# A change to a kernel

A Trainium2 kernel in raw Bass. Each change is traced through the code before it is run; then its result is given, and at the end why.

## The inputs

From the reference program:

~~~python
kernel_name = 'mk_decoder_preln_d1_seqx_r2_47ac77'
~~~

The reference program's inputs, by name, type and shape:

~~~text
x: float32 [16, 224, 512]
ctx_1024: float32 [16, 750, 512]
mask_1x1xSxS2_fk1: float32 [1, 1, 224, 750]
L0_attn_norm_w: float32 [512]
L0_attn_W_in: float32 [512, 2048]
L0_attn_conv_w: float32 [1024, 4]
L0_attn_conv_b: float32 [1024]
L0_attn_W_x: float32 [1024, 96]
L0_attn_W_dt: float32 [64, 1024]
L0_attn_b_dt: float32 [1024]
L0_attn_A_log: float32 [1024, 16]
L0_attn_D: float32 [1024]
L0_attn_W_out: float32 [1024, 512]
L0_xattn_Wq: float32 [512, 512]
L0_xattn_bq: float32 [512]
L0_xattn_Wk: float32 [512, 512]
L0_xattn_bk: float32 [512]
L0_xattn_Wv: float32 [512, 512]
L0_xattn_bv: float32 [512]
L0_xattn_Wo: float32 [512, 512]
L0_xattn_bo: float32 [512]
L0_ffn_w1: float32 [2048, 512]
L0_ffn_b1: float32 [2048]
L0_ffn_w2: float32 [512, 2048]
L0_ffn_b2: float32 [512]
~~~

## The kernel

This version passes the check below. Parts that the changes do not touch are left out, as marked.

~~~python
from contextlib import ExitStack
import numpy as np
import concourse.bass as bass
from concourse import mybir
P = 128
F32 = mybir.dt.float32
F32R = mybir.dt.float32r
ALU = mybir.AluOpType
ACT = mybir.ActivationFunctionType
AX_X = mybir.AxisListType.X
BANK = 512
EPS = 1e-5
NEG_INF_SCALE = -1e9
LOG1P_SMALL = 2.0 ** -8
class Memory:
    def __init__(self, nc, stack, prefix):
        self.nc, self.stack, self.prefix = nc, stack, prefix
    def sbuf(self, name, shape, dtype=F32):
        return self.stack.enter_context(self.nc.sbuf_tensor(self.prefix + name, shape, dtype))
# ... lines 20 to 22 left out
    def inside(self, name, shape, start, dtype=F32):
        return self.nc.alloc_sbuf_tensor_at(self.prefix + name, shape, dtype, offset=start)
# ... lines 25 to 33 left out
class Steps:
    def __init__(self, engine, sem):
        self.engine, self.sem, self.count = engine, sem, 0
    def after(self, instruction):
        instruction.then_inc(self.sem, 1)
        self.count += 1
    def settle(self):
        self.engine.wait_ge(self.sem, self.count)
class Shared:
    def __init__(self, mem, D, F):
        start = mem.arena("shared", [P, D // P, F])
        row = 4 * F
        def parts(name, first):
            return [mem.inside(f"{name}_{n}", [P, D // P, D], start + (first + r) * row, F32R)
                    for n, r in (("hi", 1), ("lo", 0))]
        self.w_in = [mem.inside(f"w_in{i}", [P, D // P, 2 * P], start + i * row // 2) for i in range(3)]
# ... lines 50 to 55 stand in the diff
    engine = steps.engine
    steps.after(engine.tensor_tensor(tmp, guess, guess, ALU.mult))
    steps.settle()
    steps.after(engine.tensor_tensor(tmp, tmp, value, ALU.mult))
    steps.settle()
    steps.after(engine.tensor_scalar(tmp, tmp, -0.5, 1.5, ALU.mult, ALU.add))
    steps.settle()
    return engine.tensor_tensor(out, tmp, guess, ALU.mult)
def mamba_phase(nc, t, x1_dram, bc_dram, du_dram, v_dram, mv1, wsum, shared):
    B, L, D = t["x"].shape
    TT = L // 2
    KD = D // P
    DI = t["W_out"].shape[0]
    M = DI // P
# ... lines 70 to 74 left out
    TAPS = t["conv_w"].shape[1]
    DA = 2
    RING = 8
    REPS = 3
    PAIRS = M // 2
    SLOTS = G4 * M
# ... lines 81 to 87 left out
    WINS = len(shared.w_in)
    KC = 125
    CHUNKS = t["ctxT"].shape[2] // KC
# ... lines 91 to 93 left out
    with ExitStack() as stack:
        mem = Memory(nc, stack, "a_")
        w_in, wv, ctx, v_out = shared.w_in, shared.wv, shared.ctx, shared.v_out
# ... lines 97 to 104 left out
        ident = mem.sbuf("ident", [P, P])
# ... lines 106 to 119 left out
        hT = mem.sbuf("hT", [P, KD, L])
# ... lines 121 to 135 left out
        S = mem.semaphores(
            "weights", "w_out_in", "w_in0", "w_in1", "w_in2", "wk_in", "wv_in", "ctx0", "ctx1",
            "v_ps", "v", "v_out0", "v_out1",
            "xin0", "xin1", "xin2", "xin3", "xout0", "xout1", "xout2", "xout3", "piece", "bc_stored",
            "bc0", "bc1", "du_out", "rep0", "rep1", "rep2",
            "a_exp", "const", "log_small", "squares", "guess", "gain", "h", "res", "hT_ps", "hT", "x_ps", "z_ps",
# ... lines 142 to 158 left out
        def rows(buffer):
# ... lines 160 to 162 left out
        def tensor_program():
            freed = [None] * BANKS
            turn = [0]
            def take_bank(unit, sem, value):
# ... lines 167 to 192 left out
            def project(b, name, pair):
                pe.wait_ge(S["hT"], 2 * (b + 1))
                unit = in_unit(b, name, pair)
                pe.wait_ge(S[f"w_in{unit % WINS}"], 16 * (unit // WINS + 1))
# ... lines 197 to 259 left out
        def scalar_program():
            steps = Steps(act, S["act_step"])
            def decays(g):
# ... lines 263 to 269 left out
                for q in range(Q):
                    e = act.activation(rows(states[:, g % DA, :])[:, q, 1:ROW], rep[tile % REPS][:, j, 0, :], ACT.Exp,
                                       scale=a_neg[:, g % SLOTS, q:q + 1])
                e.then_inc(S["dA"], 1)
            def guess_rsqrt(b):
# ... lines 275 to 277 left out
                act.activation(guess[:], guess[:], ACT.Exp, scale=-0.5).then_inc(S["guess"], 1)
            def normalise(b):
# ... lines 280 to 282 left out
                for i in range(2):
                    act.activation(h[:, i, :], xt[b % XS][:, i, :], ACT.Identity, scale=rsqrt[:, 1, i:i + 1],
                                   bias=gain[:, 0, i:i + 1]).then_inc(S["h"], 1)
                act.wait_ge(S["h"], 2 * (b + 1))
                for i in range(2):
                    e = act.activation(xt[b % XS][:, i, :], xt[b % XS][:, i, :], ACT.Identity, scale=gain[:, 1, i:i + 1],
                                       bias=gain[:, 2, i:i + 1])
                e.then_inc(S["res"], 1)
            def keep_hT(b):
                if b:
                    act.wait_ge(S["z_ps"], PAIRS * b)
                for half in range(2):
                    act.wait_ge(S["hT_ps"], 2 * b + half + 1)
# ... lines 296 to 299 left out
                    e.then_inc(S["hT"], 1)
            def keep_v(b, c):
# ... lines 302 to 305 left out
                act.activation(v_out[n % 2][0:KC, :], work[0:KC, bank_of["v", b, c], :], ACT.Copy).then_inc(S["v"], 1)
            def last_tap(b, pair):
                bank = bank_of["x", b, pair]
                act.wait_ge(S["x_ps"], PAIRS * b + pair + 1)
                if b:
                    act.wait_ge(S["dt"], b)
                for j in range(2):
                    m = 2 * pair + j
                    tap = act.activation(conv[:, m, :], work[:, bank, j * L:(j + 1) * L], ACT.Identity,
                                         scale=conv_w[:, m, TAPS - 1:TAPS], bias=conv_b[:, m:m + 1])
                tap.then_inc(S["tap"], 1)
            def keep_z(b, pair):
                bank = bank_of["z", b, pair]
                act.wait_ge(S["z_ps"], PAIRS * b + pair + 1)
                if b >= ZS:
                    act.wait_ge(S["gated"], b - ZS + 1)
                act.activation(zs[b % ZS][:, 2 * pair:2 * pair + 2, :],
                               work[:, bank, 0:2 * L].rearrange("p (j l) -> p j l", j=2),
                               ACT.Copy).then_inc(S["z"], 1)
            def silus_x(b):
                act.wait_ge(S["conv"], PAIRS * (b + 1))
# ... lines 327 to 344 left out
            def softplus_parts(b, pair):
                n = PAIRS * b + pair
                cols = slice(2 * pair, 2 * pair + 2)
# ... lines 348 to 355 left out
                act.activation(view, conv[:, cols, :], ACT.Square, scale=3.0 ** -0.5,
                               bias=series_bias[:]).then_inc(S["square"], 1)
            def softplus_log(b, pair):
                n = PAIRS * b + pair
                cols = slice(2 * pair, 2 * pair + 2)
# ... lines 361 to 419 left out
        def vector_program():
# ... lines 421 to 445 left out
            def softplus_series(b, pair):
                cols = slice(2 * pair, 2 * pair + 2)
# ... lines 448 to 455 left out
            def scan_states(g):
# ... lines 457 to 461 left out
                dve.tensor_tensor_scan(state if g % G4 else whole, state, whole, 0.0, ALU.mult,
                                       ALU.add).then_inc(S["scan"], 1)
# ... lines 464 to 470 left out
            def add_y(turn_of):
# ... lines 472 to 475 left out
                dve.tensor_tensor(dst, dst, yps[:, 0:2 * L].rearrange("p (j l) -> p j l", j=2),
                                  ALU.add).then_inc(S["y"], 1)
            def add_residual(b, i):
                bank = bank_of["o", b, i]
                dve.wait_ge(S["o_ps"], 2 * b + i + 1)
                dve.wait_ge(S["res"], b + 1)
                dve.tensor_tensor(xt[b % XS][:, i, :], xt[b % XS][:, i, :], work[0:TT, bank, :],
                                  ALU.add).then_inc(S["sum"], 1)
# ... lines 484 to 487 left out
            def split_hi():
                dve.wait_ge(S["wk_in"], 16)
                dve.tensor_copy(shared.k[0][:], shared.raw_k[:]).then_inc(S["kv_hi"], 1)
# ... lines 491 to 522 left out
        def gpsimd_program():
            steps = Steps(pool, S["pool_step"])
            def squares_of(b):
# ... lines 526 to 530 left out
                pool.tensor_scalar(squares[:, 1, :], mv[:, :, 1], 1.0 + EPS, EPS * EPS, ALU.mult,
                                   ALU.add).then_inc(S["squares"], 1)
            def gains(b):
                pool.wait_ge(S["guess"], b + 1)
                pool.wait_ge(S["squares"], b + 1)
                if b:
                    pool.wait_ge(S["res"], b)
# ... lines 538 to 542 left out
            def inputs(g):
# ... lines 544 to 548 left out
                if g >= RING:
                    pool.wait_ge(S["y_ps"], (g - RING) // G4 + 1)
# ... lines 551 to 557 left out
            def softplus_sum(b):
                pool.wait_ge(S["part"], PAIRS * (b + 1))
                pool.wait_ge(S["log_part"], PAIRS * (b + 1))
                pool.tensor_tensor(dt, dt, conv[:], ALU.add).then_inc(S["dt"], 1)
# ... lines 562 to 566 left out
            def gate(b):
                pool.wait_ge(S["y"], PAIRS * (b + 1))
# ... lines 569 to 596 left out
        def sync_program():
# ... lines 598 to 636 left out
            def load_wk():
                for n in range(CHUNKS * B - 2, CHUNKS * B):
                    sp.wait_ge(S[f"v_out{n % 2}"], 16 * (n // 2 + 1))
                sp.dma_start(shared.raw_k[:], t["Wk"].rearrange("(k p) d -> p k d", p=P)).then_inc(S["wk_in"], 16)
            def load_w_in(b, name, pair):
                unit = in_unit(b, name, pair)
                if unit >= WINS:
                    before = unit - WINS
                    sp.wait_ge(S["z_ps" if before % 2 else "x_ps"], before // 2 + 1)
                first = 2 * pair * P + (DI if name == "z" else 0)
                sp.dma_start(w_in[unit % WINS][:],
                             t["W_in"].rearrange("(k p) m -> p k m", p=P)[:, :, first:first + 2 * P]
                             ).then_inc(S[f"w_in{unit % WINS}"], 16)
            def load_ctx(n):
                if n >= 2:
                    sp.wait_ge(S["v_ps"], 2 * (n - 1))
                b, first = n // (CHUNKS // 2), n % (CHUNKS // 2) * 2 * KC
# ... lines 654 to 656 left out
            def store_v(b, c):
                n = CHUNKS * b + c
                sp.wait_ge(S["v"], n + 1)
                sp.dma_start(v_dram[b, c * KC:(c + 1) * KC, :], v_out[n % 2][0:KC, :]).then_inc(S[f"v_out{n % 2}"], 16)
# ... lines 661 to 703 left out
def rstd_of_rows(act, steps, mem, S, mv, rstd):
    dve = steps.engine
    rows, tiles, _ = mv.shape
    var_eps, guess, tmp = (mem.sbuf(n, [rows, tiles]) for n in ("row_var", "row_guess", "row_tmp"))
    dve.tensor_scalar(var_eps[:], mv[:, :, 1], EPS, None, ALU.add).then_inc(S["row_var"], 1)
# ... lines 709 to 711 left out
    act.activation(guess[:], guess[:], ACT.Exp, scale=-0.5).then_inc(S["row_guess"], 1)
    dve.wait_ge(S["row_guess"], 1)
    newton_rsqrt(steps, rstd[:], guess[:], var_eps[:], tmp[:]).then_inc(S["rstd"], 1)
def attention_phase(nc, t, x1_dram, x2_dram, v_dram, mv_dram, mv1, mv2, shared):
    B, D, KEYS = t["ctxT"].shape
    L = x1_dram.shape[1]
    TT = L // 2
    KD = D // P
    HEADS = 16
    DH = D // HEADS
    GROUP = P // DH
    GROUPS = HEADS // GROUP
    SLOTS = HEADS
    KC = 125
    CHUNKS = KEYS // KC
    HALF = KEYS // 2
# ... lines 728 to 734 stand in the diff
    assert KC * CHUNKS == KEYS and CHUNKS % 2 == 0 and 2 * L <= BANK and HPAD <= BANK
    pe, act, dve, pool, sp = nc.tensor, nc.scalar, nc.vector, nc.gpsimd, nc.sync
    with ExitStack() as stack:
        mem = Memory(nc, stack, "b_")
        wk = shared.k
        wq = mem.sbuf("wq", [P, KD, D])
        wo = mem.sbuf("wo", [P, KD, D])
        bq = mem.sbuf("bq", [P, KD])
        bk = mem.sbuf("bk", [P, KD])
        bv = mem.sbuf("bv", [P, KD])
        bv_wide = mem.sbuf("bv_wide", [P, KD, TT])
        bo = mem.sbuf("bo", [P, D])
# ... lines 747 to 769 stand in the diff
        tps = mem.psum("tps", [P, 2, BANK])
        ups = mem.psum("ups", [P, 2, BANK])
# ... lines 772 to 790 stand in the diff
            def take_bank(unit, sem, value):
                bank = bank_of[unit] = count[0] % 2
                count[0] += 1
                if freed[bank] is not None:
                    pe.wait_ge(*freed[bank])
                freed[bank] = (S[sem], value)
                return bank
            def signal(unit, instruction):
                unit_of[unit] = unit_of.get("last", 0) + 1
                unit_of["last"] = unit_of[unit]
                instruction.then_inc(S["unit"], 1)
            def transpose_h(b, part):
                bank = take_bank(("hT", b, part), "hT", 2 * b + part + 1)
                pe.wait_ge(S["ln"], b + 1)
                for k2 in range(2):
                    for i in range(2):
                        mm = pe.transpose(ups[:, bank, k2 * L + i * TT:k2 * L + (i + 1) * TT],
                                          ln[:, i, (2 * part + k2) * P:(2 * part + k2 + 1) * P], ident[0:TT, 0:TT])
                signal(("hT", b, part), mm)
            def project_k(b, g, half):
                G = b * GROUPS + g
                bank = take_bank(("k", G, half), "k32", 2 * G + half + 1)
                pe.wait_ge(S["ctx_lo"], KD * (b + 1))
                cols = slice(half * HPAD, (half + 1) * HPAD)
                for n, (i, j) in enumerate(TERMS):
                    for k in range(KD):
                        mm = pe.matmul(ups[:, bank, 0:HPAD], wk[i][:, k, g * P:(g + 1) * P], ctx[j][:, k, cols],
                                       start=(n == 0 and k == 0), stop=(n == 2 and k == KD - 1))
                signal(("k", G, half), mm)
            def value_bias():
                bank = take_bank("bv", "bo", 1)
                pe.wait_ge(S["bv"], 1)
# ... lines 823 to 826 left out
                signal("bv", mm)
            def project_q(b, g):
                G = b * GROUPS + g
                bank = take_bank(("q", G, 0), "q32", G + 1)
                pe.wait_ge(S["hT"], 2 * (b + 1))
                if G == 0:
                    pe.wait_ge(S["wq_in"], 16)
                for k in range(KD):
                    mm = pe.matmul(ups[:, bank, 0:L], wq[:, k, g * P:(g + 1) * P], hT[:, k, :],
# ... lines 836 to 867 stand in the diff
                pe.wait_ge(S["rwide"], G + 1)
                for i in range(2):
                    mm = pe.matmul(ups[:, bank, i * TT:(i + 1) * TT], rwide[:, i].rearrange("p j d -> p (j d)"),
                                   ident[0:TT, 0:TT], start=True, stop=True)
                signal(("r", G, 0), mm)
            def weigh_v(b, g):
                G = b * GROUPS + g
                bank = take_bank(("pv", G, 0), "oT", G + 1)
                pe.wait_ge(S["pt_act"], 2 * GROUP * (G + 1))
                pe.wait_ge(S["pt_dve"], GROUP * (G + 1))
                pe.wait_ge(S[f"v{b % 2}"], 16 * (b // 2 + 1))
                for c in range(CHUNKS):
# ... lines 880 to 886 stand in the diff
                pe.wait_ge(S["oT"], GROUPS * (b + 1))
                for g in range(GROUPS):
                    mm = pe.matmul(ups[0:TT, bank, :], oT[b % 2][:, g, i * TT:(i + 1) * TT], wo[:, g, :],
                                   start=(g == 0), stop=(g == GROUPS - 1))
                signal(("o", b, i), mm)
# ... lines 892 to 927 stand in the diff
                if b:
                    act.wait_ge(S["unit"], unit_of["q", b * GROUPS - 1, 0])
                act.activation(hT[:, 2 * part:2 * part + 2, :],
                               ups[:, bank_of["hT", b, part], 0:2 * L].rearrange("p (k l) -> p k l", k=2),
                               ACT.Copy).then_inc(S["hT"], 1)
            def keep_k(G, half):
# ... lines 934 to 942 stand in the diff
                g = G % GROUPS
                act.wait_ge(S["unit"], unit_of["q", G, 0])
# ... lines 945 to 976 stand in the diff
                    act.wait_ge(S["oT"], G)
                act.activation(rb[:], ups[:, bank_of["r", G, 0], 0:L], ACT.Copy).then_inc(S["rb"], 1)
            def sign_w1(k):
# ... lines 980 to 1014 stand in the diff
                if b:
                    dve.wait_ge(S["unit"], unit_of["hT", b - 1, 1])
                else:
                    dve.wait_ge(S["rstd"], 1)
                for i in range(2):
                    e = dve.tensor_scalar(ln[:, i, :], xt[b % 2][:, i, :], mv1[:, 2 * b + i, 0:1],
                                          rstd[:, 2 * b + i:2 * b + i + 1], ALU.subtract, ALU.mult)
                e.then_inc(S["ln"], 1)
            def split_ctx(b, k):
                n = b * KD + k
                dve.wait_ge(S[f"raw{n % RAWS}"], 16 * (n // RAWS + 1))
                if b:
                    dve.wait_ge(S["unit"], unit_of["k", b * GROUPS - 1, 1])
                dve.tensor_copy(ctx[0][:, k, :], raw[n % RAWS][:]).then_inc(S["ctx_hi"], 1)
            def widen_bv():
                dve.tensor_copy(bv_wide[:], bv[:].unsqueeze(2).broadcast_to([P, KD, TT])).then_inc(S["bv"], 1)
            def fold_bv():
# ... lines 1032 to 1074 stand in the diff
                if G:
                    dve.wait_ge(S["unit"], unit_of["r", G - 1, 0])
                steps.after(dve.reciprocal(rsum[:], esum[:, :, g * GROUP:(g + 1) * GROUP]))
                steps.settle()
                for i in range(2):
                    e = dve.tensor_copy(rwide[:, i], rsum[:, i, :].unsqueeze(2).broadcast_to([TT, GROUP, DH]))
                e.then_inc(S["rwide"], 1)
            def scale_o(b, g):
                G = b * GROUPS + g
                dve.wait_ge(S["pv"], G + 1)
                dve.wait_ge(S["rb"], G + 1)
                if b >= 2:
                    dve.wait_ge(S["unit"], unit_of["o", b - 2, 1])
                dve.tensor_tensor(oT[b % 2][:, g, :], ups[:, bank_of["pv", G, 0], 0:L], rb[:],
                                  ALU.mult).then_inc(S["oT"], 1)
            def add_residual(b, i):
                dve.wait_ge(S["unit"], unit_of["o", b, i])
                dve.wait_ge(S["res"], b + 1)
                dve.tensor_tensor(xt[b % 2][:, i, :], xt[b % 2][:, i, :], ups[0:TT, bank_of["o", b, i], :],
                                  ALU.add).then_inc(S["x2"], 1)
            def row_stats(b):
                dve.wait_ge(S["x2"], 2 * (b + 1))
                if b:
                    dve.wait_ge(S["stats"], b)
                for i in range(2):
                    e = dve.bn_stats(stats[:, i, :], xt[b % 2][:, i, :])
                e.then_inc(S["x2_read"], 1)
                dve.wait_ge(S["x2_read"], b + 1)
                for i in range(2):
                    e = dve.bn_aggr(mv2[:, 2 * b + i, :], stats[:, i, :])
                e.then_inc(S["stats"], 1)
# ... lines 1106 to 1142 stand in the diff
                        add_residual(b, 0)
                    if at == SLOTS + 7:
                        add_residual(b, 1)
        def gpsimd_program():
            last = []
            def in_order():
                if last:
                    pool.wait_ge(*last.pop())
            def split_ctx(b, k):
                n = b * KD + k
                pool.wait_ge(S["ctx_hi"], n + 1)
                if b:
                    pool.wait_ge(S["unit"], unit_of["k", b * GROUPS - 1, 1])
                in_order()
                pool.tensor_tensor(ctx[1][:, k, :], raw[n % RAWS][:], ctx[0][:, k, :].bitcast(F32),
                                   ALU.subtract).then_inc(S["ctx_lo"], 1)
                last.append((S["ctx_lo"], n + 1))
            def add_bo(b):
                pool.wait_ge(S["ln"], b + 1)
                in_order()
                if b == 0:
                    pool.wait_ge(S["bo"], 1)
                for i in range(2):
                    e = pool.tensor_tensor(xt[b % 2][:, i, :], xt[b % 2][:, i, :], bo[0:TT, :], ALU.add)
                e.then_inc(S["res"], 1)
                last.append((S["res"], b + 1))
# ... lines 1169 to 1177 stand in the diff
            def load_x1(b):
                if b >= 2:
                    sp.wait_ge(S[f"xout{b % 2}"], 16 * (b // 2))
                    sp.wait_ge(S["x2_read"], b - 1)
                sp.dma_start(xt[b % 2][:], x1_dram[b].rearrange("(i p) d -> p i d", p=TT)).then_inc(S[f"xin{b % 2}"], 16)
            def load_ctx(b, k):
                n = b * KD + k
                if n >= RAWS:
                    sp.wait_ge(S["ctx_lo"], n - RAWS + 1)
                sp.dma_start(raw[n % RAWS][:, 0:KEYS],
                             t["ctxT"][b].rearrange("(k p) s -> p k s", p=P)[:, k, :]).then_inc(S[f"raw{n % RAWS}"], 16)
# ... lines 1189 to 1195 left out
            def load_v(b):
                if b >= 2:
                    sp.wait_ge(S["pv"], GROUPS * (b - 1))
                sp.dma_start(v[b % 2][:], v_dram[b].rearrange("(c p) d -> p c d", p=KC)).then_inc(S[f"v{b % 2}"], 16)
            def load_w1():
                sp.wait_ge(S["unit"], unit_of["k", B * GROUPS - 1, 1])
                sp.dma_start(shared.raw_1[:], t["w1T"].rearrange("(k p) f -> p k f", p=P)).then_inc(S["w1_in"], 16)
            sp.wait_ge(S["pads"], RAWS)
            for slot in slots:
                if slot == N_ALL - 6:
# ... lines 1206 to 1221 left out
        for tile in raw:
            dve.memset(tile[:, KEYS:KPAD], 0.0).then_inc(S["pads"], 1)
# ... lines 1224 to 1227 left out
        act.dma_start(bo[:], t["bo"].partition_broadcast(P)).then_inc(S["rows"], 16)
# ... lines 1229 to 1237 left out
def ffn_phase(nc, t, x2_dram, mv_dram, out, wsum, shared):
    B, L, D = x2_dram.shape
    TILES = 4
    T = TILES * P
    STEPS = B * L // T
    KD = D // P
    F = t["w1"].shape[0]
    FT = F // P
# ... lines 1246 to 1248 left out
    with ExitStack() as stack:
        mem = Memory(nc, stack, "c_")
        s1 = shared.s1
        place = mem.arena("w2", [P, FT, D])
# ... lines 1253 to 1255 left out
        ident = mem.sbuf("ident", [P, P])
# ... lines 1257 to 1264 left out
        ln = mem.sbuf("ln", [P, TILES, D])
        hT = [[mem.sbuf(f"hT{i}_{n}", [P, KD, T], F32R) for n in ("hi", "lo")] for i in range(2)]
# ... lines 1267 to 1269 left out
        tps = mem.psum("tps", [P, BANK])
        fps = mem.psum("fps", [P, 3, BANK])
        ops = mem.psum("ops", [P, TILES, BANK])
        S = mem.semaphores(
            "weights", *(f"w2_{a}" for a in range(KD)), "xin0", "xin1", "xin2", "xout0", "xout1", "xout2",
            "mv_in", "row_var", "row_log", "row_guess", "rstd", "alpha1", "const", "alpha2_ps", "alpha2", "sign",
            "ln", "res", "h_ps", "h_hi", "h_lo", "f_ps", "gelu", "g_hi", "g_lo", "o_ps", "o_tile", "prod", "sum",
            "dve_step")
# ... lines 1278 to 1283 left out
        def tensor_program():
# ... lines 1285 to 1290 left out
            def transpose_h(c, k):
                pe.wait_ge(S["ln"], c + 1)
# ... lines 1293 to 1338 left out
        def scalar_program():
# ... lines 1340 to 1344 left out
            def keep_h(c, k):
# ... lines 1346 to 1348 left out
                act.activation(hT[c % 2][0][:, k, :], tps[:, 0:T], ACT.Copy).then_inc(S["h_hi"], 1)
            def gelu(n):
# ... lines 1351 to 1354 left out
                act.activation(g32[n % 2][:], fps[:, n % 3, 0:T], ACT.Gelu, scale=alpha1[:, f:f + 1],
                               bias=b1[:, f:f + 1]).then_inc(S["gelu"], 1)
# ... lines 1357 to 1365 left out
        def vector_program(steps):
            dve.wait_ge(S["weights"], 16 * 3)
            dve.tensor_scalar(alpha1[:], wsum[:, 0:FT], 1.0 / D, None, ALU.mult).then_inc(S["alpha1"], 1)
            dve.tensor_reduce(alpha2[:], wsum[:, FT:].rearrange("p (r c) -> p r c", c=F // D), AX_X,
                              ALU.add).then_inc(S["const"], 1)
# ... lines 1371 to 1376 left out
            dve.tensor_copy(alpha2_row[:], tps[:, 0:D]).then_inc(S["alpha2"], 1)
            dve.wait_ge(S["alpha2"], 1)
            dve.wait_ge(S["rstd"], 1)
            def normalise(c):
# ... lines 1381 to 1387 left out
                e.then_inc(S["ln"], 1)
            def split_h(c, k):
                hi, lo = hT[c % 2]
                dve.wait_ge(S["h_hi"], c * KD + k + 1)
                dve.tensor_tensor(lo[:, k, :], tps[:, 0:T], hi[:, k, :].bitcast(F32), ALU.subtract).then_inc(S["h_lo"], 1)
# ... lines 1393 to 1416 left out
        def gpsimd_program():
            pool.wait_ge(S["weights"], 16 * 3)
            def add_b2(c):
                pool.wait_ge(S["ln"], c + 1)
                for i in range(TILES):
                    e = pool.tensor_tensor(xt[c % 3][:, i, :], xt[c % 3][:, i, :], b2[:], ALU.add)
                e.then_inc(S["res"], 1)
            def split_g(n):
                hi, lo = gT[n % (LAG + 1)]
                pool.wait_ge(S["g_hi"], n + 1)
                pool.tensor_tensor(lo[:], g32[n % 2][:], hi[:].bitcast(F32), ALU.subtract).then_inc(S["g_lo"], 1)
            def add_out(c):
                pool.wait_ge(S["res"], c + 1)
                for i in range(TILES):
                    m = c * TILES + i
                    pool.wait_ge(S["prod"], m + 1)
                    pool.tensor_tensor(xt[c % 3][:, i, :], xt[c % 3][:, i, :], prod[m % 2][:],
                                       ALU.add).then_inc(S["sum"], 1)
# ... lines 1435 to 1473 left out
def decoder_layer(nc, t, out):
    B, L, D = t["x"].shape
    TT = L // 2
    N = (t["W_x"].shape[1] - t["W_dt"].shape[0]) // 2
    F = t["w1"].shape[0]
# ... lines 1479 to 1484 left out
    with ExitStack() as stack:
        mem = Memory(nc, stack, "")
# ... lines 1487 to 1489 left out
        shared = Shared(mem, D, F)
# ... lines 1491 to 1493 left out
def kernel(**inputs):
# ... lines 1495 to 1508 left out
    arrays = {"x": i["x"], "ctxT": i["ctx_1024"].transpose(0, 2, 1), "mask": i["mask_1x1xSxS2_fk1"][0, 0],
              "ident": np.eye(P, dtype=np.float32), "fold": np.tile(np.eye(32, dtype=np.float32), (4, 1)), **mamba, **xattn, **ffn}
# ... lines 1511 to 1518 left out
~~~

## The check

Each version is built for the chip and then run in the instruction-level simulator with its race detector on. The run must end, and the outputs must be finite and agree with the reference within bounds. A version can fail by a data race, a semaphore race, a deadlock, NaN or inf, wrong values, a read of memory that it has not written, or a refusal by the build. The simulator fills memory that was never written with NaN and refuses most reads of bytes that still belong to an earlier tile. The race detector takes semaphore waits and drains, with what follows from them, as order. Queue order serves between TensorE's matmuls and transposes, except in the row-tile case below; on another engine it does not order a compute instruction's write after an earlier compute instruction's read, whatever the distance. It also counts as data races, when nothing orders them, two engines on one PSUM bank and 32-partition quadrant, reads included; two matmuls from different row tiles of one tiling mode into one bank and quadrant; and two Pool instructions in which different Q7 cores both read or both write the same 16 partitions, the cores being counted from each operand's start partition. A wait on an engine's compute instruction covers its earlier compute instructions. Most reads of SBUF or PSUM bytes last written under another tensor's name are refused, padding included.

## Change 1, to the kernel above

~~~diff
--- before.py
+++ after.py
@@ -50,6 +50,7 @@
         self.v_out = [mem.inside(f"v_out{i}", [P, D], start + (6 + i) * row // 4) for i in range(2)]
         self.wv = mem.inside("wv", [P, D // P, D], start + 2 * row)
         self.ctx = [mem.inside(f"ctx{i}", [P, D // P, D // 2], start + (6 + i) * row // 2) for i in range(2)]
+        self.spare = start + 2 * row
         self.raw_k, self.k = mem.inside("raw_k", [P, D // P, D], start), parts("wk", 0)
         self.raw_1, self.s1 = mem.inside("raw_w1", [P, D // P, F], start), mem.inside("s1", [P, D // P, F], start, F32R)
 def newton_rsqrt(steps, out, guess, value, tmp):
@@ -728,7 +729,6 @@
     HPAD = HALF + HALF % 2
     KPAD = 2 * HPAD
     PAIRS = CHUNKS // 2
-    RING = GROUP + 1
     RAWS = 4
     SCALE = float(DH) ** -0.5
     N_ALL = B * SLOTS
@@ -747,23 +747,22 @@
         ident = mem.sbuf("ident", [P, P])
         mask = mem.sbuf("mask", [TT, 2, KEYS])
         rstd = mem.sbuf("rstd", [TT, 2 * B])
-        raw = [mem.sbuf(f"raw{i}", [P, KPAD]) for i in range(RAWS)]
+        raw = [mem.inside(f"raw{i}", [P, KPAD], shared.spare + 4 * i * KPAD) for i in range(RAWS)]
         ctx = [mem.sbuf(f"ctx_{n}", [P, KD, KPAD], F32R) for n in ("hi", "lo")]
         k32 = [mem.sbuf(f"k32_{i}", [P, KPAD]) for i in range(2)]
         q32 = [mem.sbuf(f"q32_{i}", [P, L]) for i in range(2)]
-        k_stack = [mem.sbuf(f"k_stack{j}", [P, KPAD], F32R) for j in range(GROUP)]
-        q_stack = [mem.sbuf(f"q_stack{j}", [P, L], F32R) for j in range(GROUP)]
         v = [mem.sbuf(f"v{i}", [KC, CHUNKS, D]) for i in range(2)]
         xt = [mem.sbuf(f"xt{i}", [TT, 2, D]) for i in range(2)]
         ln = mem.sbuf("ln", [TT, 2, D])
         stats = mem.sbuf("stats", [TT, 2, 6])
         hT = mem.sbuf("hT", [P, KD, L])
-        sc = [mem.sbuf(f"sc{i}", [TT, 2, KEYS]) for i in range(2)]
-        nmax = mem.sbuf("nmax", [TT, 2, HEADS])
+        sc = [mem.sbuf(f"sc{i}", [TT, GROUP, KEYS]) for i in range(2)]
+        half_min = mem.sbuf("half_min", [TT, 2, GROUP])
+        nmax = mem.sbuf("nmax", [TT, 2, GROUP])
         esum = mem.sbuf("esum", [TT, 2, HEADS])
         rsum = mem.sbuf("rsum", [TT, 2, GROUP])
         rwide = mem.sbuf("rwide", [TT, 2, GROUP, DH])
-        pT = [mem.sbuf(f"pT{i}", [KC, CHUNKS, L]) for i in range(RING)]
+        pT = [mem.sbuf(f"pT{i}", [KC, 2, GROUP * CHUNKS, TT]) for i in range(2)]
         rb = mem.sbuf("rb", [P, L])
         oT = [mem.sbuf(f"oT{i}", [P, GROUPS, L]) for i in range(2)]
         sps = mem.psum("sps", [P, 4, BANK])
@@ -772,19 +771,19 @@
         S = mem.semaphores(
             "weights", "wq_in", "rows", "mask_in", "wo_in", "w1_in", *(f"raw{i}" for i in range(RAWS)),
             "xin0", "xin1", "xout0", "xout1", "pads", "row_var", "row_log", "row_guess", "rstd",
-            "ln", "res", "unit", "hT", "ctx_hi", "ctx_lo", "k32", "q32", "v0", "v1", "bv", "bo", "k_hi", "k_lo", "k_again",
-            "q_hi", "q_lo", "s_ps", "stacks", "bq", "mask", "ttr", "exp", "t_ps", "pt_act", "pt_dve",
+            "ln", "res", "unit", "hT", "ctx_hi", "ctx_lo", "k32", "q32", "v0", "v1", "bv", "bo",
+            "s_ps", "bq", "mask", "ttr", "nmax", "exp", "t_ps", "pt_act", "pt_dve",
             "rwide", "rb", "pv", "oT", "x2", "x2_read", "stats", "stats_out", "dve_step")
         TERMS = ((0, 0), (0, 1), (1, 0))
         slots = range(-13, B * SLOTS + SLOTS // 2 + 1)
         unit_of, bank_of = {}, {}
-        def heads_before(G):
-            return GROUP * (G - 1)
-        def quadrant(n, turn):
-            start = (n + turn) % GROUP * DH
-            return slice(start, start + DH)
         def pairs_of(tile):
             return tile // PAIRS, tile % PAIRS
+        def place(m, pair):
+            first = m % 2 * 2 * CHUNKS + 4 * pair
+            return pT[m // GROUP % 2][:, m // 2 % 2, first:first + 4, :]
+        def transposed(tile):
+            return tps[0:KC, tile % 2, 0:4 * TT].rearrange("p (c l) -> p c l", c=4)
         def tensor_program():
             freed = [None, None]
             count = [0]
@@ -836,32 +835,30 @@
                                    start=(k == 0), stop=(k == KD - 1))
                 signal(("q", G, 0), mm)
             def scores(n):
-                pe.wait_ge(S["k_hi"], n + 1)
-                pe.wait_ge(S["k_lo"], n + 1)
-                pe.wait_ge(S["k_again"], n + 1)
-                pe.wait_ge(S["q_hi"], n + 1)
-                pe.wait_ge(S["q_lo"], n + 1)
-                for i in range(2):
-                    if n:
-                        pe.wait_ge(S["ttr"], 2 * (n - 1) + i + 1)
-                    for half in range(2):
-                        mm = pe.matmul(sps[0:TT, 2 * i + half, 0:HPAD], q_stack[n % GROUP][:, i * TT:(i + 1) * TT],
-                                       k_stack[n % GROUP][:, half * HALF:half * HALF + HPAD], start=True, stop=True)
-                    mm.then_inc(S["s_ps"], 1)
-            def transpose_p(n, pair):
-                tile = n * PAIRS + pair
-                pe.wait_ge(S["exp"], 2 * (n + 1))
+                G, i, half = n // GROUP, n // 2 % 2, n % 2
+                pe.wait_ge(S["k32"], 2 * (G + 1))
+                pe.wait_ge(S["q32"], G + 1)
+                if n:
+                    pe.wait_ge(S["ttr"], GROUP * n)
+                for j in range(GROUP):
+                    rows = slice(j * DH, (j + 1) * DH)
+                    mm = pe.matmul(sps[0:TT, j, 0:HALF], q32[G % 2][rows, i * TT:(i + 1) * TT],
+                                   k32[G % 2][rows, half * HALF:(half + 1) * HALF], start=True, stop=True)
+                mm.then_inc(S["s_ps"], 1)
+            def transpose_p(m, pair):
+                tile = m * PAIRS + pair
+                pe.wait_ge(S["exp"], 2 * m + (1 if pair == 0 else 2))
                 if tile >= 2:
-                    m, before = pairs_of(tile - 2)
+                    n, before = pairs_of(tile - 2)
                     if before == 1:
-                        pe.wait_ge(S["pt_dve"], m + 1)
+                        pe.wait_ge(S["pt_dve"], n + 1)
                     else:
-                        pe.wait_ge(S["pt_act"], 2 * m + before // 2 + 1)
-                for c2 in range(2):
-                    c = 2 * pair + c2
-                    for i in range(2):
-                        mm = pe.transpose(tps[0:KC, tile % 2, c2 * L + i * TT:c2 * L + (i + 1) * TT],
-                                          sc[n % 2][:, i, c * KC:(c + 1) * KC], ident[0:TT, 0:TT])
+                        pe.wait_ge(S["pt_act"], 2 * n + before // 2 + 1)
+                for c in range(4):
+                    head, chunk = divmod(4 * pair + c, CHUNKS)
+                    mm = pe.transpose(tps[0:KC, tile % 2, c * TT:(c + 1) * TT],
+                                      sc[m // 2 % 2][:, 2 * (m % 2) + head, chunk * KC:(chunk + 1) * KC],
+                                      ident[0:TT, 0:TT])
                 mm.then_inc(S["t_ps"], 1)
             def spread_sums(G):
                 bank = take_bank(("r", G, 0), "rb", G + 1)
@@ -880,7 +877,7 @@
                     for j in range(GROUP):
                         mm = pe.matmul(ups[j * DH:(j + 1) * DH, bank, 0:L],
                                        v[b % 2][:, c, (g * GROUP + j) * DH:(g * GROUP + j + 1) * DH],
-                                       pT[(G * GROUP + j) % RING][:, c, :], start=(c == 0), stop=(c == CHUNKS - 1))
+                                       pT[G % 2][:, :, j * CHUNKS + c, :], start=(c == 0), stop=(c == CHUNKS - 1))
                 mm.then_inc(S["pv"], 1)
             def out_proj(b, i):
                 bank = take_bank(("o", b, i), "x2", 2 * b + i + 1)
@@ -892,36 +889,36 @@
             pe.wait_ge(S["weights"], 16 * 4)
             value_bias()
             for slot in slots:
-                before = 1 <= slot <= N_ALL
+                before = 2 <= slot <= N_ALL + 1
                 if 0 <= slot < N_ALL:
                     scores(slot)
                 if before:
-                    transpose_p(slot - 1, 0)
+                    transpose_p(slot - 2, 0)
                 for b in range(B):
                     at = slot - b * SLOTS
-                    if -6 <= at < -6 + SLOTS and (at + 6) % 4 == 0:
-                        project_k(b, (at + 6) // 4, 0)
-                    if -5 <= at < -5 + SLOTS and (at + 5) % 4 == 0:
-                        project_k(b, (at + 5) // 4, 1)
                     if -4 <= at < -4 + SLOTS and (at + 4) % 4 == 0:
-                        project_q(b, (at + 4) // 4)
-                    if 5 <= at < 5 + SLOTS and (at - 5) % 4 == 0:
-                        weigh_v(b, (at - 5) // 4)
+                        project_k(b, (at + 4) // 4, 0)
+                    if -3 <= at < -3 + SLOTS and (at + 3) % 4 == 0:
+                        project_k(b, (at + 3) // 4, 1)
+                    if -2 <= at < -2 + SLOTS and (at + 2) % 4 == 0:
+                        project_q(b, (at + 2) // 4)
+                    if 6 <= at < 6 + SLOTS and (at - 6) % 4 == 0:
+                        weigh_v(b, (at - 6) // 4)
                 if before:
-                    transpose_p(slot - 1, 1)
+                    transpose_p(slot - 2, 1)
                 for b in range(B):
                     at = slot - b * SLOTS
                     if at == -5:
                         transpose_h(b, 0)
                         transpose_h(b, 1)
-                    if 5 <= at < 5 + SLOTS and (at - 5) % 4 == 0:
-                        spread_sums(b * GROUPS + (at - 5) // 4)
+                    if 6 <= at < 6 + SLOTS and (at - 6) % 4 == 0:
+                        spread_sums(b * GROUPS + (at - 6) // 4)
                     if at == SLOTS + 4:
                         out_proj(b, 0)
                     if at == SLOTS + 7:
                         out_proj(b, 1)
                 if before:
-                    transpose_p(slot - 1, 2)
+                    transpose_p(slot - 2, 2)
         def scalar_program():
             def keep_hT(b, part):
                 act.wait_ge(S["unit"], unit_of["hT", b, part])
@@ -934,9 +931,7 @@
                 g = G % GROUPS
                 act.wait_ge(S["unit"], unit_of["k", G, half])
                 if G >= 2:
-                    act.wait_ge(S["k_lo"], heads_before(G))
-                    act.wait_ge(S["k_hi"], heads_before(G))
-                    act.wait_ge(S["k_again"], heads_before(G))
+                    act.wait_ge(S["s_ps"], GROUP * (G - 1))
                 act.activation(k32[G % 2][:, half * HPAD:(half + 1) * HPAD], ups[:, bank_of["k", G, half], 0:HPAD],
                                ACT.Identity, bias=bk[:, g:g + 1]).then_inc(S["k32"], 1)
             def keep_q(G):
@@ -945,32 +940,25 @@
                 if G == 0:
                     act.wait_ge(S["bq"], 1)
                 if G >= 2:
-                    act.wait_ge(S["q_lo"], heads_before(G))
+                    act.wait_ge(S["s_ps"], GROUP * (G - 1))
                 act.activation(q32[G % 2][:], ups[:, bank_of["q", G, 0], 0:L], ACT.Identity, bias=bq[:, g:g + 1],
                                scale=SCALE).then_inc(S["q32"], 1)
-            def stack_k_again(n):
-                G = n // GROUP
-                act.wait_ge(S["k32"], 2 * (G + 1))
-                if n >= GROUP:
-                    act.wait_ge(S["s_ps"], 2 * (n - GROUP + 1))
-                act.activation(k_stack[n % GROUP][quadrant(n, 2), :], k32[G % 2][quadrant(n, 0), :],
-                               ACT.Copy).then_inc(S["k_again"], 1)
-            def exponentials(n):
-                h = n % HEADS
-                for i in range(2):
-                    act.wait_ge(S["ttr"], 2 * n + i + 1)
-                    if n >= HEADS:
-                        act.wait_ge(S["rwide"], n // GROUP - GROUPS + 1)
-                    act.activation(sc[n % 2][:, i, :], sc[n % 2][:, i, :], ACT.Exp, scale=-1.0,
-                                   bias=nmax[:, i, h:h + 1], accum_out=esum[:, i, h:h + 1]).then_inc(S["exp"], 1)
-            def keep_pT(n, pair):
-                tile = n * PAIRS + pair
+            def exponentials(m):
+                G, block = m // GROUP, m // 2
+                act.wait_ge(S["nmax"], block + 1)
+                if G >= GROUPS:
+                    act.wait_ge(S["rwide"], G - GROUPS + 1)
+                for j in range(2 * (m % 2), 2 * (m % 2) + 2):
+                    head = G % GROUPS * GROUP + j
+                    act.activation(sc[block % 2][:, j, :], sc[block % 2][:, j, :], ACT.Exp, scale=-1.0,
+                                   bias=nmax[:, block % 2, j:j + 1],
+                                   accum_out=esum[:, block % 2, head:head + 1]).then_inc(S["exp"], 1)
+            def keep_pT(m, pair):
+                tile = m * PAIRS + pair
                 act.wait_ge(S["t_ps"], tile + 1)
-                if n >= RING:
-                    act.wait_ge(S["pv"], (n - RING) // GROUP + 1)
-                act.activation(pT[n % RING][:, 2 * pair:2 * pair + 2, :],
-                               tps[0:KC, tile % 2, 0:2 * L].rearrange("p (c l) -> p c l", c=2),
-                               ACT.Copy).then_inc(S["pt_act"], 1)
+                if m >= 2 * GROUP:
+                    act.wait_ge(S["pv"], m // GROUP - 1)
+                act.activation(place(m, pair), transposed(tile), ACT.Copy).then_inc(S["pt_act"], 1)
             def keep_sums(G):
                 act.wait_ge(S["unit"], unit_of["r", G, 0])
                 if G:
@@ -980,35 +968,31 @@
                 act.wait_ge(S["w1_in"], 16)
                 act.activation(shared.s1[:, k, :], shared.raw_1[:, k, :], ACT.Sign)
             for slot in slots:
-                before = 1 <= slot <= N_ALL
+                before = 2 <= slot <= N_ALL + 1
                 if slot == -6:
                     act.dma_start(mask[:], t["mask"].rearrange("(i p) k -> p i k", p=TT)).then_inc(S["mask_in"], 16)
-                    act.wait_ge(S["stacks"], 2 * GROUP)
                 if slot - N_ALL - 3 in range(KD):
                     sign_w1(slot - N_ALL - 3)
                 if before:
-                    keep_pT(slot - 1, 0)
-                if 0 <= slot < N_ALL:
-                    exponentials(slot)
+                    exponentials(slot - 2)
+                    keep_pT(slot - 2, 0)
                 for b in range(B):
                     at = slot - b * SLOTS
-                    if -6 <= at < -6 + SLOTS and (at + 6) % 4 == 0:
-                        keep_k(b * GROUPS + (at + 6) // 4, 0)
-                    if -5 <= at < -5 + SLOTS and (at + 5) % 4 == 0:
-                        keep_k(b * GROUPS + (at + 5) // 4, 1)
                     if -4 <= at < -4 + SLOTS and (at + 4) % 4 == 0:
-                        keep_q(b * GROUPS + (at + 4) // 4)
-                if 0 <= slot + 2 < N_ALL:
-                    stack_k_again(slot + 2)
+                        keep_k(b * GROUPS + (at + 4) // 4, 0)
+                    if -3 <= at < -3 + SLOTS and (at + 3) % 4 == 0:
+                        keep_k(b * GROUPS + (at + 3) // 4, 1)
+                    if -2 <= at < -2 + SLOTS and (at + 2) % 4 == 0:
+                        keep_q(b * GROUPS + (at + 2) // 4)
                 for b in range(B):
                     at = slot - b * SLOTS
                     if at == -5:
                         keep_hT(b, 0)
                         keep_hT(b, 1)
-                    if 5 <= at < 5 + SLOTS and (at - 5) % 4 == 0:
-                        keep_sums(b * GROUPS + (at - 5) // 4)
+                    if 6 <= at < 6 + SLOTS and (at - 6) % 4 == 0:
+                        keep_sums(b * GROUPS + (at - 6) // 4)
                 if before:
-                    keep_pT(slot - 1, 2)
+                    keep_pT(slot - 2, 2)
         def vector_program(steps):
             def normalise(b):
                 dve.wait_ge(S[f"xin{b % 2}"], 16 * (b // 2 + 1))
@@ -1032,43 +1016,31 @@
                 dve.wait_ge(S["unit"], unit_of["bv"])
                 dve.wait_ge(S["rows"], 16)
                 dve.tensor_tensor(bo[0:TT, :], bo[0:TT, :], ups[0:TT, bank_of["bv"], :], ALU.add).then_inc(S["bo"], 1)
-            def stack_head(n):
-                G = n // GROUP
-                ks, qs, k, q = k_stack[n % GROUP], q_stack[n % GROUP], k32[G % 2], q32[G % 2]
-                rows = quadrant(n, 0)
-                dve.wait_ge(S["k32"], 2 * (G + 1))
-                if n >= GROUP:
-                    dve.wait_ge(S["s_ps"], 2 * (n - GROUP + 1))
-                dve.tensor_copy(ks[rows, :], k[rows, :]).then_inc(S["k_hi"], 1)
-                dve.wait_ge(S["q32"], G + 1)
-                steps.after(dve.tensor_copy(qs[rows, :], q[rows, :]))
-                dve.tensor_copy(qs[quadrant(n, 1), :], q[rows, :]).then_inc(S["q_hi"], 1)
-                dve.wait_ge(S["k_hi"], n + 1)
-                dve.tensor_tensor(ks[quadrant(n, 1), :], k[rows, :], ks[rows, :].bitcast(F32),
-                                  ALU.subtract).then_inc(S["k_lo"], 1)
-                steps.settle()
-                dve.tensor_tensor(qs[quadrant(n, 2), :], q[rows, :], qs[rows, :].bitcast(F32),
-                                  ALU.subtract).then_inc(S["q_lo"], 1)
             def negate_and_mask(n):
-                h = n % HEADS
+                block, half = n // 2, n % 2
+                cols = slice(half * HALF, (half + 1) * HALF)
+                dve.wait_ge(S["s_ps"], n + 1)
                 if n == 0:
                     dve.wait_ge(S["mask"], 1)
-                if n >= 2:
-                    dve.wait_ge(S["t_ps"], (n - 1) * PAIRS)
-                for i in range(2):
-                    dve.wait_ge(S["s_ps"], 2 * n + i + 1)
+                if half == 0 and block:
+                    dve.wait_ge(S["nmax"], block)
+                if half == 0 and block >= 2:
+                    dve.wait_ge(S["t_ps"], 2 * PAIRS * (block - 1))
+                for j in range(GROUP):
                     dve.tensor_tensor_reduce(
-                        out=sc[n % 2][:, i, :].rearrange("p (a k) -> p a k", a=2),
-                        in0=sps[0:TT, 2 * i:2 * i + 2, 0:HALF],
-                        in1=mask[:, i, :].rearrange("p (a k) -> p a k", a=2), scale=-1.0, scalar=3.0e38,
-                        op0=ALU.add, op1=ALU.min, accum_out=nmax[:, i, h:h + 1]).then_inc(S["ttr"], 1)
-            def keep_pT(n):
-                tile = n * PAIRS + 1
+                        out=sc[block % 2][:, j, cols], in0=sps[0:TT, j, 0:HALF], in1=mask[:, block % 2, cols],
+                        scale=-1.0, scalar=3.0e38, op0=ALU.add, op1=ALU.min,
+                        accum_out=half_min[:, half, j:j + 1]).then_inc(S["ttr"], 1)
+                if half:
+                    dve.wait_ge(S["ttr"], GROUP * (n + 1))
+                    dve.tensor_tensor(nmax[:, block % 2, :], half_min[:, 0, :], half_min[:, 1, :],
+                                      ALU.min).then_inc(S["nmax"], 1)
+            def keep_pT(m):
+                tile = m * PAIRS + 1
                 dve.wait_ge(S["t_ps"], tile + 1)
-                if n >= RING:
-                    dve.wait_ge(S["pv"], (n - RING) // GROUP + 1)
-                dve.tensor_copy(pT[n % RING][:, 2:4, :],
-                                tps[0:KC, tile % 2, 0:2 * L].rearrange("p (c l) -> p c l", c=2)).then_inc(S["pt_dve"], 1)
+                if m >= 2 * GROUP:
+                    dve.wait_ge(S["pv"], m // GROUP - 1)
+                dve.tensor_copy(place(m, 1), transposed(tile)).then_inc(S["pt_dve"], 1)
             def invert_sums(b, g):
                 G = b * GROUPS + g
                 dve.wait_ge(S["exp"], 2 * GROUP * (G + 1))
@@ -1106,37 +1078,32 @@
             dve.wait_ge(S["weights"], 16 * 4)
             widen_bv()
             for slot in slots:
-                before = 1 <= slot <= N_ALL
+                before = 2 <= slot <= N_ALL + 1
                 if slot == -6:
                     fold_bv()
                     dve.tensor_scalar(bq[:], bq[:], SCALE, None, ALU.mult).then_inc(S["bq"], 1)
-                    for tile in (*k_stack, *q_stack):
-                        dve.memset(tile[:].bitcast(F32), 0.0).then_inc(S["stacks"], 1)
-                    dve.wait_ge(S["stacks"], 2 * GROUP)
                 if slot == -1:
                     dve.wait_ge(S["mask_in"], 16)
                     dve.tensor_scalar(mask[:], mask[:], NEG_INF_SCALE, None, ALU.mult).then_inc(S["mask"], 1)
                 for b in range(B):
                     at = slot - b * SLOTS
-                    if 6 <= at < 6 + SLOTS and (at - 6) % 4 == 0:
-                        scale_o(b, (at - 6) // 4)
+                    if 7 <= at < 7 + SLOTS and (at - 7) % 4 == 0:
+                        scale_o(b, (at - 7) // 4)
                 if 0 <= slot < N_ALL:
                     negate_and_mask(slot)
                 for b in range(B):
                     at = slot - b * SLOTS
-                    if at in (-8, -7):
-                        split_ctx(b, 2 * (at + 8))
-                        split_ctx(b, 2 * (at + 8) + 1)
+                    if at in (-6, -5):
+                        split_ctx(b, 2 * (at + 6))
+                        split_ctx(b, 2 * (at + 6) + 1)
                     if at == -6:
                         normalise(b)
-                    if 5 <= at < 5 + SLOTS and (at - 5) % 4 == 0:
-                        invert_sums(b, (at - 5) // 4)
+                    if 6 <= at < 6 + SLOTS and (at - 6) % 4 == 0:
+                        invert_sums(b, (at - 6) // 4)
                     if at == SLOTS + 8:
                         row_stats(b)
-                if 0 <= slot + 2 < N_ALL:
-                    stack_head(slot + 2)
                 if before:
-                    keep_pT(slot - 1)
+                    keep_pT(slot - 2)
                 for b in range(B):
                     at = slot - b * SLOTS
                     if at == SLOTS + 4:
@@ -1169,9 +1136,9 @@
             for slot in slots:
                 for b in range(B):
                     at = slot - b * SLOTS
-                    if at in (-8, -7):
-                        split_ctx(b, 2 * (at + 8))
-                        split_ctx(b, 2 * (at + 8) + 1)
+                    if at in (-6, -5):
+                        split_ctx(b, 2 * (at + 6))
+                        split_ctx(b, 2 * (at + 6) + 1)
                     if at == -6:
                         add_bo(b)
         def sync_program():
~~~

### Trace

**Step 1. The diff, hunk by hunk.**
- `Shared`: `spare` at `start + 2 * row`.
- Constants: `RING` removed.
- Buffers: `raw` moves into the shared arena. `k_stack` and `q_stack` go. `sc` becomes [TT, 4, KEYS]. `half_min` is new, `nmax` shrinks, and `pT` becomes two tiles [KC, 2, 24, TT].
- Semaphores: the stack ones go, `nmax` comes. Helpers `place` and `transposed` are added.
- PE: `scores` uses 32-row tiles into four `sps` banks. `transpose_p`, the `weigh_v` operand and the slots change.
- ACT: `keep_k` and `keep_q` waits, `exponentials`, `keep_pT`, slots.
- DVE: `stack_head` and the memsets go. `negate_and_mask`, `keep_pT` and slots change.
- Pool: `split_ctx` moves to slots -6 and -5.

**Step 2. Constants.** D = 512 follows from DH 32, GROUP 4 and the 32-row tiles. Pairs 0, 1, 2 are the only ones called, so CHUNKS = 6, KEYS = 750, HALF = 375, HPAD = 376, KPAD = 752. L is 224, from the shape of `x`; `2 * L <= BANK` holds, with 4·TT = 448 ≤ 512.

**Step 3. Do the moved `raw` tiles collide?** The `wk` parts take rows 0 and 1 of the arena: [P, 4, 512] is 8192 bytes each, and a row is 4F. `raw` occupies 2·row to 2·row + 12032, which fits in 4 rows when F = 2048. In this phase only `raw_1` and `s1` overlap it. `load_w1` waits on `unit_of["k", B * GROUPS - 1, 1]`. That matmul waited on `ctx_lo` at KD·B, and Pool's subtract is the last reader of `raw`, itself after `ctx_hi`. So that overlap is ordered. The pad columns are written by `dve.memset(tile[:, KEYS:KPAD], 0.0)` under the `raw` names, and SP waits on `pads`. `wv` and `ctx` belong to the earlier phase. The boundary between phases is left out, but every `b_` tensor reusing `a_` space rests on it too.

**Step 4. Space.** Per partition, `raw` frees 12032, the k stacks 12032 and the q stacks 16L. `sc` adds 12000 and `pT` goes from 120L to 192L. The net is about 56L − 12064 − 64 bytes: negative for L ≤ 216, about +2.2 KB at L = 256. The old printed tensors plus arena at L = 256 already come to about 214 KB, above the 208 KiB (212992 bytes) that the Trainium skill's SBUF page calls usable. L is smaller, 224, and the growth small, about +0.4 KB. The total cannot be formed exactly.

**Step 5. Row tiles of `scores`.** Could two row tiles meet in one bank? Head j reads rows 32j and writes `sps[0:TT, j, 0:HALF]`, which is bank j, 375 fp32. Each bank sees only one row tile, in every slot. `k32` columns half·375 onward are key indices, since `keep_k` writes columns half·376 of one contiguous key axis; 0 to 751 are all written. K = 32 at starts 0, 32, 64, 96 matches the positions the TensorE page allows, and lhsT and rhs use the same rows.

**Step 6. `sps` hand-over.** Scores n waits `ttr >= 4n`, that is, all four reads of n-1. DVE waits `s_ps >= n + 1`, incremented on the last of four matmuls; a wait covers the earlier ones. No engine meets another on a bank.

**Step 7. `half_min`, `nmax`, `sc`.** Block = n//2. At half 0 of block 3, DVE waits `nmax >= 3`, so block 2's min has read `half_min`. It also waits `t_ps >= 2*3*2 = 12`, the tiles of m = 0..3, covering block 1. Those transposes waited on `exp` up to 8, so both the `sc[1]` and `nmax[:, 1]` readers are finished. At half 1 the min waits `ttr >= 4(n+1)`. The min of two minima of negated scores is −max, and `Exp(-sc + nmax)` is the shifted softmax. Mask rows use block % 2, which equals i.

**Step 8. Exponentials and sums.** m = 0 runs in slot 2, after block 0 closes in slot 1. Counts are two per m: pair 0 (head 0, chunks 0–3) waits 2m+1; pairs 1 and 2 wait 2m+2, and pair 1 does touch both heads. `invert_sums` waits 8(G+1), matching four m per group. Reuse of `esum` waits `rwide >= G - 3`, enough for the group four earlier.

**Step 9. `tps` and `pT`.** Tile 3m: the predecessor is tile 3(m-1)+1, DVE, `pt_dve >= m`. Tile 3m+1: 3(m-1)+2, `pt_act >= 2m`. Tile 3m+2: 3m, `pt_act >= 2m+1`. All agree with the increments. `place` puts m = 1, pair 2 at 12 + 8 = 20..23; `weigh_v` reads j·6 + c, so head 3 is 18..23. The indices agree and 24 entries are filled. Reuse: m = 8 waits `pv >= 1`, group 0 consumed. `weigh_v` waits 8(G+1) and 4(G+1), the full counts.

**Step 10. The operand [KC, 2, TT] of `weigh_v`.** It streams i then l, L columns into a two-dimensional output of L columns, in the order `oT` expects. Whether the builder minds three dimensions against two is not shown; the element counts agree.

**Step 11. `k32` and `q32` reuse.** `keep_k(G)` waits `s_ps >= 4(G-1)`, the scores of G-2 complete. The slot is 4G-4, while those scores end at slot 4G-5. This replaces the stack waits exactly.

**Step 12. Deadlock over `ups` and slots.** Per group: k0 at slot 0, k1 at 1, then q, pv and r at 2. The r bank is q's, freed by `keep_q` earlier in ACT's slot. The next k0 takes pv's bank, freed by `scale_o` in slot 3, which needs `rb` from slot 2. `transpose_h` at slot 11 takes the pv and r banks; `scale_o` leads DVE's slot 11. `keep_sums` needs `rwide`, whose `invert_sums` needs exponentials of the slot before and, for G > 0, the r unit of the group before. The last `scale_o` is at 19, `out_proj` at 20.

**Step 13. `split_ctx` two slots later.** The last `project_k` of batch b-1 is in slot 16b-7; the splits come at 16b-6 and 16b-5, and `project_k` of b at 16b-4. The SP load slots are left out, but their waits point to earlier work.

**Step 14. Removed names.** `stacks` and its ACT wait go together, along with `k_hi`, `q_lo` and the rest. No printed line still uses them.

**Step 15. Weighing.** Nothing traced fails. The riskiest new access is `raw` inside the arena, closed by `sp.wait_ge(S["unit"], unit_of["k", B * GROUPS - 1, 1])`. The remaining doubt is the build: space and the three-dimensional operand. The forecast is a pass.

Verdict before the run: it passes the check (chance of passing: 82 in 100).

### Result

The version deadlocked.

~~~text
DeadlockException: Deadlock detected!
simulate(): machine quiescent with 15 timeline(s) still parked — deadlock:
  Core 0: DVE waits for ACT, ACT waits for PE, PE waits for DVE.
  Core 0: DVE is stuck at I-32289 (TensorTensor, kernel.py:1060): b_rb (Sem141) is 2 and must be >= 3. ACT I-28857 (Activation, kernel.py:966) would add 1, but comes 1 instruction after I-28856, where ACT is stuck; 61 more instructions would add to 
~~~

## Trying a fix

DVE stands in `scale_o` of group 2, needing `b_rb` at 3. ACT is one instruction short of that copy in `keep_sums(2)`, likely at its wait for `unit_of["r", 2, 0]`. The cut text names no PE instruction. Recounted, slot 14 of the new schedule has `weigh_v(0, 2)` (`at` 14) and `project_q(1, 0)` (`at` -2). The loop runs b = 0 first, so with two banks pv takes X, q takes Y and `spread_sums(2)` takes X. X is freed by `oT >= 3`, the `scale_o` that waits for `rb`. Step 12 assumed q before pv, true only within one batch. The moved slots set it off. A repair must issue every q of the slot before pv, so that r gets q's bank. A second batch loop for `weigh_v` does so, and also mends slot 18 and later batch crossings.

~~~diff
--- before.py
+++ after.py
@@ -903,4 +903,6 @@
                     if -2 <= at < -2 + SLOTS and (at + 2) % 4 == 0:
                         project_q(b, (at + 2) // 4)
+                for b in range(B):
+                    at = slot - b * SLOTS
                     if 6 <= at < 6 + SLOTS and (at - 6) % 4 == 0:
                         weigh_v(b, (at - 6) // 4)
~~~

In slots 14 and 18 the order becomes q, pv, r, so r waits for `q32`, which ACT supplies before `keep_sums`. The next unit waits for `oT` from `scale_o` a slot later. Recounting the turns through `transpose_h` at slot 11 and `out_proj` at 20 and 23 shows no other cycle. No count or space changes. A race or wrong value that the deadlock hid, or a left-out load order, remains possible. Chance of passing: 85 in 100.

The patched version passed the check.

The run confirms that issuing q before pv in slots 14 and 18 breaks the cycle, and no second fault showed in the check; the patched version was not run on a chip. The patch cures the fault: it adds no wait, moves no unit to another slot and keeps all that the change set out to do. The word "must" in the try is too strong: pv and r in a slot without a q, as before the change, would break this cycle too. Left-out load lines stayed unseen, as the forecast says.

## Why change 1 failed

`take_bank` alternates two `ups` banks by call order, and every take waits for the release of the unit two takes earlier. A unit may therefore not take the bank of one whose release depends on that unit; r and pv are such a pair.

Before the change, q fell on slots -4, 0, 4, … and pv with r on 5, 9, 13, …, so no q came between them.

The code decides the case. The waits form a cycle, so a chip would hang as well.

The trace in hindsight. Step 12 went wrong: "Per group: k0 at slot 0, k1 at 1, then q, pv and r at 2. The r bank is q's". That order was taken from a slot where q and pv share `b`, and assumed for every group.

The printed `for b in range(B):` encloses both tests. `-2 <= at < -2 + SLOTS` ends for `b` = 0 at slot 13, so slot 14's q comes from `b` = 1. Listing the takes of that slot would have shown pv, q, r.

Step 15's "Nothing traced fails" rested on step 12 and is false with it. Step 15 left the build as the main doubt. The message shows that the version built and ran past two groups. The patched version passed with the same operand of `weigh_v` and the same buffers, so neither doubt was a fault.

To carry over. When a schedule change puts two takers of a rotating PSUM bank in one slot of a loop over batches, list the takes by hand at a slot where two batches overlap. Check that no tile takes the bank of one whose release depends on it.
